# A change to a kernel

A Trainium2 kernel in Tile for eight cores. Each change is traced through the code before it is run; then its result is given, and at the end why.

## The reference

~~~python
import numpy as np
import jax
import jax.numpy as jnp
def _softmax(x, axis=-1):
    return jax.nn.softmax(x, axis=axis)
def _gelu(x):
    return jax.nn.gelu(x, approximate=True)
def _silu(x):
    return jax.nn.silu(x)
def _sigmoid(x):
    return jax.nn.sigmoid(x)
def _layernorm(x, axis=-1, eps=1e-05):
    m = jnp.mean(x, axis=axis, keepdims=True)
    v = jnp.var(x, axis=axis, keepdims=True)
    return (x - m) / jnp.sqrt(v + eps)
def _scatter_add(tgt, idx, src, axis=0):
    return tgt.at[idx].add(src)
def _segment_sum(src, seg, n):
    return jax.ops.segment_sum(src, seg, n)
kernel_name = 'mk_seq_postln_d1_jaxref_r8_e421c1'
def setup_float32(seed: int=0):
    np.random.seed(seed)
    _w = jnp.asarray
    def _L0_attn_setup():
        import jax, jax.numpy as jnp
        import numpy as np
        NEG_INF = -1e+30
        def rotary_pos_emb(x):
            B, T, H, D = x.shape
            exponents = (jnp.arange(0, D, 2)[:D // 2] // D).astype(jnp.float32)
            freqs = 1.0 / jnp.power(jnp.float32(1000.0), exponents)
            theta = jnp.arange(T, dtype=jnp.float32)[:, None] * freqs[None, :]
            cos = jnp.cos(theta)[None, :, None, :]
            sin = jnp.sin(theta)[None, :, None, :]
            xr = x.astype(jnp.float32).reshape(B, T, H, D // 2, 2)
            x0, x1 = (xr[..., 0], xr[..., 1])
            out = jnp.stack([x0 * cos - x1 * sin, x0 * sin + x1 * cos], axis=-1)
            return out.reshape(B, T, H, D).astype(x.dtype)
        def attention_fwd(x, wq, wk, wv, wo, n_heads=32):
            B, T, C = x.shape
            hd = C // n_heads
            xq = (x @ wq.T).reshape(B, T, n_heads, hd)
            xk = (x @ wk.T).reshape(B, T, n_heads, hd)
            xv = (x @ wv.T).reshape(B, T, n_heads, hd)
            xq = rotary_pos_emb(xq)
            xk = rotary_pos_emb(xk)
            scale = hd ** (-0.5)
            scores = jnp.einsum('bqhd,bkhd->bhqk', xq, xk) * scale
            causal = jnp.tril(jnp.ones((T, T), dtype=bool))
            scores = jnp.where(causal[None, None], scores, NEG_INF)
            probs = jax.nn.softmax(scores.astype(jnp.float32), axis=-1).astype(xq.dtype)
            out = jnp.einsum('bhqk,bkhd->bqhd', probs, xv).reshape(B, T, C)
            return out @ wo.T
        key = jax.random.key(0)
        ks = jax.random.split(key, 5)
        B, T, C = (2, 256, 512)
        s = 0.02
        return {'x': jax.random.normal(ks[0], (B, T, C), jnp.float32), 'wq': jax.random.normal(ks[1], (C, C), jnp.float32) * s, 'wk': jax.random.normal(ks[2], (C, C), jnp.float32) * s, 'wv': jax.random.normal(ks[3], (C, C), jnp.float32) * s, 'wo': jax.random.normal(ks[4], (C, C), jnp.float32) * s}
    _L0_attn_in = _L0_attn_setup()
    def _L0_ffn_setup():
        import jax, jax.numpy as jnp
        import numpy as np
        HIDDEN = 512
        INTER = 1376
        def _ternary_quantize(w):
            scale = jnp.mean(jnp.abs(w))
            return jnp.clip(jnp.round(w / scale), -1.0, 1.0) * scale
        key = jax.random.key(0)
        kx, kg, ku, kd = jax.random.split(key, 4)
        x = jax.random.normal(kx, (2, 256, HIDDEN), dtype=jnp.float32)
        w_gate = _ternary_quantize(jax.random.normal(kg, (INTER, HIDDEN), dtype=jnp.float32) * 0.02)
        w_up = _ternary_quantize(jax.random.normal(ku, (INTER, HIDDEN), dtype=jnp.float32) * 0.02)
        w_down = _ternary_quantize(jax.random.normal(kd, (HIDDEN, INTER), dtype=jnp.float32) * 0.02)
        return {'x': x, 'w_gate': w_gate, 'w_up': w_up, 'w_down': w_down}
    _L0_ffn_in = _L0_ffn_setup()
    _d = {'L0_attn_x': _L0_attn_in['x'], 'L0_attn_wq': _L0_attn_in['wq'], 'L0_attn_wk': _L0_attn_in['wk'], 'L0_attn_wv': _L0_attn_in['wv'], 'L0_attn_wo': _L0_attn_in['wo'], 'L0_ffn_w_gate': _L0_ffn_in['w_gate'], 'L0_ffn_w_up': _L0_ffn_in['w_up'], 'L0_ffn_w_down': _L0_ffn_in['w_down']}
    _x0 = _d['L0_attn_x']
    _d['L0_attn_x'] = jax.random.normal(jax.random.fold_in(jax.random.key(0), 1), (4, 256, 512), dtype=_x0.dtype)
    del _x0
    return _d
def reference_float32(L0_attn_x, L0_attn_wq, L0_attn_wk, L0_attn_wv, L0_attn_wo, L0_ffn_w_gate, L0_ffn_w_up, L0_ffn_w_down):
    def _L0_attn_ref(x, wq, wk, wv, wo):
        import jax, jax.numpy as jnp
        import numpy as np
        NEG_INF = -1e+30
        def rotary_pos_emb(x):
            B, T, H, D = x.shape
            exponents = (jnp.arange(0, D, 2)[:D // 2] // D).astype(jnp.float32)
            freqs = 1.0 / jnp.power(jnp.float32(1000.0), exponents)
            theta = jnp.arange(T, dtype=jnp.float32)[:, None] * freqs[None, :]
            cos = jnp.cos(theta)[None, :, None, :]
            sin = jnp.sin(theta)[None, :, None, :]
            xr = x.astype(jnp.float32).reshape(B, T, H, D // 2, 2)
            x0, x1 = (xr[..., 0], xr[..., 1])
            out = jnp.stack([x0 * cos - x1 * sin, x0 * sin + x1 * cos], axis=-1)
            return out.reshape(B, T, H, D).astype(x.dtype)
        def attention_fwd(x, wq, wk, wv, wo, n_heads=32):
            B, T, C = x.shape
            hd = C // n_heads
            xq = (x @ wq.T).reshape(B, T, n_heads, hd)
            xk = (x @ wk.T).reshape(B, T, n_heads, hd)
            xv = (x @ wv.T).reshape(B, T, n_heads, hd)
            xq = rotary_pos_emb(xq)
            xk = rotary_pos_emb(xk)
            scale = hd ** (-0.5)
            scores = jnp.einsum('bqhd,bkhd->bhqk', xq, xk) * scale
            causal = jnp.tril(jnp.ones((T, T), dtype=bool))
            scores = jnp.where(causal[None, None], scores, NEG_INF)
            probs = jax.nn.softmax(scores.astype(jnp.float32), axis=-1).astype(xq.dtype)
            out = jnp.einsum('bhqk,bkhd->bqhd', probs, xv).reshape(B, T, C)
            return out @ wo.T
        return attention_fwd(x, wq, wk, wv, wo)
    def _L0_ffn_ref(x, w_gate, w_up, w_down):
        import jax, jax.numpy as jnp
        import numpy as np
        HIDDEN = 512
        INTER = 1376
        def _ternary_quantize(w):
            scale = jnp.mean(jnp.abs(w))
            return jnp.clip(jnp.round(w / scale), -1.0, 1.0) * scale
        xf = x.astype(jnp.float32) / 128.0
        gate = jnp.einsum('bsh,ih->bsi', xf, w_gate)
        up = jnp.einsum('bsh,ih->bsi', xf, w_up)
        inter = jax.nn.silu(gate) * up
        inter_q = jnp.trunc(jnp.clip(inter * 128.0, -128.0, 127.0)).astype(jnp.int8)
        down = jnp.einsum('bsi,hi->bsh', inter_q.astype(jnp.float32), w_down)
        out = jnp.trunc(jnp.clip(down * 128.0, -128.0, 127.0)).astype(jnp.int8)
        return out
    x = L0_attn_x
    x = _layernorm(x + _L0_attn_ref(x, L0_attn_wq, L0_attn_wk, L0_attn_wv, L0_attn_wo), axis=-1)
    x = _layernorm(x + _L0_ffn_ref(x, L0_ffn_w_gate, L0_ffn_w_up, L0_ffn_w_down), axis=-1)
    return x
_drawn_inputs = setup_float32
def setup_float32(seed=0):
    import zlib
    import numpy as np
    out = dict(_drawn_inputs(seed))
    spreads = {}
    factors = {'L0_attn_wq': 8.0, 'L0_attn_wk': 7.902}
    for name, (base, spread) in spreads.items():
        noise = np.random.default_rng([zlib.crc32(name.encode()), seed]).standard_normal(out[name].shape)
        drawn = base * np.exp(spread * noise) if base else spread * noise
        out[name] = jnp.asarray(drawn.astype(out[name].dtype))
    for name, factor in factors.items():
        out[name] = (out[name] * factor).astype(out[name].dtype)
    return out
def setup_inputs():
    return {k: jnp.asarray(v).astype(jnp.bfloat16) for k, v in setup_float32(0).items()}
def reference(**inputs):
    out = reference_float32(**{k: v.astype(jnp.float32) for k, v in inputs.items()})
    return jax.tree.map(lambda v: v.astype(jnp.bfloat16), out)
~~~

## The kernel

This version passes the check below.

~~~python
import numpy as np
import ml_dtypes
from concourse import mybir
import concourse.bass as bass
BF = mybir.dt.bfloat16
F32 = mybir.dt.float32
I8 = mybir.dt.int8
ALU = mybir.AluOpType
ACTF = mybir.ActivationFunctionType
AX = mybir.AxisListType
BIG = -30000.0
CUT = 0.5 - 2.0 ** -17
EPS = 1e-5
INTER = 1376
NBLK = 11
def input_shard_spec():
    return {"L0_attn_x": (("core_a", "core_b"), None, None)}
def _tables():
    t = np.arange(256)
    cs = np.stack([np.cos(t.astype(np.float64)), np.sin(t.astype(np.float64))])
    ktab = np.broadcast_to(cs.reshape(1, 512), (128, 512))
    rows = [np.r_[0:64, 192:256], np.r_[64:128, 128:192]]
    f32_dyn = np.concatenate([np.broadcast_to(0.25 * cs[:, r].reshape(1, 256), (128, 256)) for r in rows], axis=0)
    bf_dyn = []
    for r in rows:
        mask = np.where(np.arange(256)[None, :] <= r[:, None], 0.0, BIG)
        cap = np.empty((128, 128))
        k = np.arange(128)[:, None]
        cap[:, :64] = np.where(k <= r[None, :64], 0.0, BIG)
        cap[:, 64:] = np.where(k + 128 <= r[None, 64:], 0.0, BIG)
        bf_dyn.append(np.concatenate([mask, cap.T], axis=1))
    bf_dyn = np.concatenate(bf_dyn, axis=0)
    eye = np.eye(128)
    R = np.zeros((128, 128))
    for i in range(0, 128, 2):
        R[i, i + 1] = 1
        R[i + 1, i] = -1
    folds = []
    for p in range(2):
        keep = ((np.arange(128) // 16) % 2 == p).astype(float)[None, :]
        for a, b in ((eye, R), (-R, eye)):
            folds += [a * keep, b * keep]
    sel, ssum = np.zeros((2, 128, 128)), np.zeros((2, 128, 128))
    for p in range(2):
        for r in range(4):
            for d in range(16):
                sel[p, 32 * r + d, 32 * r + 16 * p + d] = 1
                ssum[p, 32 * r + 16, 32 * r + 16 * p + d] = 1
    bf_st = np.concatenate([eye, eye[:, 64:]] + folds + [sel[0], sel[1], ssum[0], ssum[1]], axis=1)
    c = lambda a, d: np.ascontiguousarray(a.astype(d))
    return (c(ktab, np.float32), c(f32_dyn, np.float32),
            c(bf_dyn, ml_dtypes.bfloat16), c(bf_st, ml_dtypes.bfloat16))
def kernel(tc, ins, outs):
    nc = tc.nc
    out = outs[0]
    x = ins["L0_attn_x"]
    ktab_n, qtab_n, bfd_n, bfs_n = _tables()
    ktab_d = nc.inline_tensor(ktab_n, name="ktab")
    qtab_d = nc.inline_tensor(qtab_n, name="qtab")
    bfd_d = nc.inline_tensor(bfd_n, name="bfdyn")
    bfs_d = nc.inline_tensor(bfs_n, name="bfst")
    with tc.sbuf_pool(name="sb", bufs=1) as sb, tc.psum_pool(name="ps", bufs=1) as ps:
        half = nc.gpsimd.partition_id() % 2
        bfs = sb.tile([128, 1728], BF, name="bfs")
        ktab = sb.tile([128, 512], F32, name="ktab")
        qtab = sb.tile([128, 256], F32, name="qtab")
        bfd = sb.tile([128, 384], BF, name="bfd")
        xq = sb.tile([128, 512], BF, name="xq")
        xT = sb.tile([128, 4, 256], BF, name="xT")
        wkT = sb.tile([128, 4, 512], BF, name="wkT")
        wqT = sb.tile([128, 4, 512], BF, name="wqT")
        wvT = sb.tile([128, 4, 512], BF, name="wvT")
        woT = sb.tile([128, 4, 512], BF, name="woT")
        wgT = sb.tile([128, 4, INTER], BF, name="wgT")
        wuT = sb.tile([128, 4, INTER], BF, name="wuT")
        wdT = sb.tile([128, NBLK, 512], BF, name="wdT")
        nc.sync.dma_start_transpose(out=xT[:], in_=x[0])
        nc.sync.dma_start_transpose(out=wkT[:], in_=ins["L0_attn_wk"][:, :])
        nc.sync.dma_start_transpose(out=wqT[:], in_=ins["L0_attn_wq"][:, :])
        nc.sync.dma_start_transpose(out=wvT[:], in_=ins["L0_attn_wv"][:, :])
        nc.sync.dma_start_transpose(out=woT[:], in_=ins["L0_attn_wo"][:, :])
        nc.sync.dma_start_transpose(out=wgT[:], in_=ins["L0_ffn_w_gate"][:, :])
        nc.sync.dma_start_transpose(out=wuT[:], in_=ins["L0_ffn_w_up"][:, :])
        wd = ins["L0_ffn_w_down"]
        nc.sync.dma_start_transpose(out=wdT[:, 0:10, :], in_=wd[:, 0:1280])
        nc.sync.dma_start_transpose(out=wdT[:, 10:11, :], in_=wd[:, INTER - 128:INTER])
        nc.scalar.dma_start(out=bfs[:], in_=bfs_d[:, :])
        nc.scalar.dma_start(out=ktab[:], in_=ktab_d[:, :])
        nc.gpsimd.dma_start(out=xq[0:64, :], in_=x[0, bass.ds(half * 64, 64), :])
        nc.gpsimd.dma_start(out=xq[64:128, :], in_=x[0, bass.ds(192 - half * 64, 64), :])
        nc.gpsimd.dma_start(out=qtab[:], in_=qtab_d[bass.ds(half * 128, 128), :])
        nc.gpsimd.dma_start(out=bfd[:], in_=bfd_d[bass.ds(half * 128, 128), :])
        eye, eyeX = bfs[:, 0:128], bfs[:, 0:192]
        fold = [bfs[:, 192 + 128 * i:320 + 128 * i] for i in range(8)]
        sel = [bfs[:, 1216 + 128 * i:1344 + 128 * i] for i in range(2)]
        ssum = [bfs[:, 1472 + 128 * i:1600 + 128 * i] for i in range(2)]
        mask, cap = bfd[:, 0:256], bfd[:, 256:384]
        vS = sb.tile([128, 2, 32, 32], BF, name="vS")
        nc.gpsimd.memset(vS[:, :, :, 16:32], 1.0)
        mhalf = sb.tile([128, 1], F32, name="mhalf")
        nc.gpsimd.memset(mhalf[:], -0.5)
        S = ps.tile([128, 4, 512], F32, name="S")
        T = ps.tile([128, 4, 512], F32, name="T")
        MM = nc.tensor.matmul
        xqT = sb.tile([128, 4, 128], BF, name="xqT")
        xqp = T[:, 3, 0:256].bitcast(BF)
        for k in range(4):
            nc.tensor.transpose(xqp[:, 128 * k:128 * k + 128], xq[:, 128 * k:128 * k + 128], eye)
        nc.scalar.copy(xqT[:].rearrange("p a b -> p (a b)"), xqp)
        kS = sb.tile([128, 4, 2, 256], BF, name="kS")
        q4 = sb.tile([128, 2, 512], BF, name="q4")
        qS = sb.tile([128, 4, 512], BF, name="qS")
        negm = sb.tile([128, 4, 2, 4], BF, name="negm")
        P = sb.tile([128, 32, 192], BF, name="P")
        aP = sb.tile([128, 8, 128], BF, name="aP")
        pq = S[:, 0, :]
        for t in range(4):
            for k in range(4):
                MM(pq[:, 128 * t:128 * t + 128], wqT[:, k, 128 * t:128 * t + 128], xqT[:, k, :],
                   start=(k == 0), stop=(k == 3))
        for i in range(2):
            nc.vector.tensor_mul(q4[:, i, :].rearrange("p (t q) -> p t q", t=4),
                                 pq.rearrange("p (t q) -> p t q", t=4),
                                 qtab[:, 128 * i:128 * i + 128].unsqueeze(1).broadcast_to([128, 4, 128]))
        for i in range(4):
            MM(T[:, i, :], fold[2 * i], q4[:, 0, :], start=True, stop=False)
            MM(T[:, i, :], fold[2 * i + 1], q4[:, 1, :], start=False, stop=True)
            nc.scalar.copy(qS[:, i, :], T[:, i, :])
        def qop(t, p, i, r, c0, c1):
            return qS[32 * r:32 * r + 32, 2 * p + i, 128 * t + c0:128 * t + c1]
        def kop(t, i, r, c0, c1):
            return kS[32 * r:32 * r + 32, t, i, c0:c1]
        for t in range(4):
            pk = T[:, t % 2, 0:256]
            for k in range(4):
                MM(pk, wkT[:, k, 128 * t:128 * t + 128], xT[:, k, :], start=(k == 0), stop=(k == 3))
            nc.vector.tensor_mul(kS[:, t, :, :], pk.unsqueeze(1).broadcast_to([128, 2, 256]),
                                 ktab[:].rearrange("p (a b) -> p a b", a=2))
            for p in range(2):
                o = 256 * p
                for j in range(4):
                    MM(S[:, j, o:o + 256], eye, mask, start=True, stop=False)
                for i in range(2):
                    for j in range(4):
                        MM(S[:, j, o:o + 256], qop(t, p, i, j, 0, 128), kop(t, i, j, 0, 256),
                           start=False, stop=(i == 1))
                nc.vector.tensor_reduce(negm[:, t, p, :], S[:, :, o:o + 256], axis=AX.X,
                                        op=ALU.max, negate=True)
        for b in range(2):
            pv = T[:, 2 + b, :]
            for k in range(4):
                MM(pv, xT[:, k, 128 * b:128 * b + 128], wvT[:, k, :], start=(k == 0), stop=(k == 3))
            nc.scalar.copy(vS[:, b, :, 0:16], pv.rearrange("p (h d) -> p h d", d=16))
        for g in range(8):
            t, p = g // 2, g % 2
            o = 192 * (g % 2)
            for j in range(4):
                MM(T[:, j, o:o + 192], negm[:, t, p, j:j + 1].to_broadcast([128, 128]), eyeX, start=True, stop=False)
            for j in range(4):
                MM(T[:, j, o:o + 256].rearrange("p (a b) -> p a b", a=2)[:, :, 0:64], cap, eye, start=False, stop=False)
            for i in range(2):
                for j in range(4):
                    MM(T[:, j, o:o + 128], kop(t, i, j, 0, 128), qop(t, p, i, j, 0, 128), start=False, stop=False)
                for j in range(4):
                    MM(T[:, j, o + 128:o + 192], kop(t, i, j, 128, 256), qop(t, p, i, j, 64, 128), start=False, stop=(i == 1))
            Pg = P[:, 4 * g:4 * g + 4, :]
            nc.scalar.activation(Pg, T[:, :, o:o + 192], ACTF.Exp)
            pa = T[:, g % 4, 384:512]
            for j in range(4):
                h = 8 * t + 2 * j + p
                r = slice(32 * j, 32 * j + 32)
                MM(pa[r, :], vS[:, 0, h, :], P[:, 4 * g + j, 0:128], start=True, stop=False)
                MM(pa[r, 64:128], vS[:, 1, h, :], P[:, 4 * g + j, 128:192], start=False, stop=True)
            nc.scalar.copy(aP[:, g, :], pa)
        num = S[:, 0, :].rearrange("p (a b) -> p a b", a=4)
        den = S[:, 1, :].rearrange("p (a b) -> p a b", a=4)
        for p in range(2):
            MM(num, sel[p], aP[:, p::2, :], start=(p == 0), stop=(p == 1))
            MM(den, ssum[p], aP[:, p::2, :], start=(p == 0), stop=(p == 1))
        rden = sb.tile([128, 4, 128], F32, name="rden")
        aT = sb.tile([128, 4, 128], BF, name="aT")
        nc.vector.reciprocal(rden[:], den)
        nc.vector.tensor_mul(aT[:], num, rden[:])
        po = S[:, 2, :]
        for k in range(4):
            MM(po, aT[:, k, :], woT[:, k, :], start=(k == 0), stop=(k == 3))
        def layernorm(y, dsts, nm):
            st = sb.tile([128, 6], F32, name=nm + "st")
            mv = sb.tile([128, 2], F32, name=nm + "mv")
            ve = sb.tile([128, 1], F32, name=nm + "ve")
            rs = sb.tile([128, 1], F32, name=nm + "rs")
            nc.vector.bn_stats(st[:], y)
            nc.vector.bn_aggr(mv[:], st[:])
            nc.gpsimd.tensor_scalar(ve[:], mv[:, 1:2], EPS, None, ALU.add)
            nc.gpsimd.tensor_tensor(rs[:], ve[:], mhalf[:], ALU.pow)
            for d in dsts:
                nc.vector.tensor_scalar(d, y, mv[:, 0:1], rs[:], ALU.subtract, ALU.mult)
        y1 = sb.tile([128, 512], F32, name="y1")
        hb = sb.tile([128, 512], BF, name="hb")
        hf = sb.tile([128, 512], F32, name="hf")
        nc.vector.tensor_add(y1[:], po, xq[:])
        layernorm(y1[:], [hb[:], hf[:]], "l1")
        hp = S[:, 3, 0:256].bitcast(BF)
        hT = sb.tile([128, 4, 128], BF, name="hT")
        for k in range(4):
            nc.tensor.transpose(hp[:, 128 * k:128 * k + 128], hb[:, 128 * k:128 * k + 128], eye)
        nc.scalar.copy(hT[:].rearrange("p a b -> p (a b)"), hp)
        qb = sb.tile([128, NBLK, 128], BF, name="qb")
        pd = S[:, 3, :]
        groups = [(0, 4), (4, 8), (8, 11)]
        for gi, (b0, b1) in enumerate(groups):
            w = 128 * (b1 - b0)
            pg = T[:, 2 * (gi % 2), :]
            pu = T[:, 2 * (gi % 2) + 1, :]
            for b in range(b0, b1):
                c0 = 128 * b if b < 10 else INTER - 128
                sl = slice(128 * (b - b0), 128 * (b - b0) + 128)
                for k in range(4):
                    MM(pg[:, sl], wgT[:, k, c0:c0 + 128], hT[:, k, :], start=(k == 0), stop=(k == 3))
                for k in range(4):
                    MM(pu[:, sl], wuT[:, k, c0:c0 + 128], hT[:, k, :], start=(k == 0), stop=(k == 3))
            s = sb.tile([128, 512], F32, name=f"s{gi}")
            v = sb.tile([128, 512], F32, name=f"v{gi}")
            cl = sb.tile([128, 512], F32, name=f"cl{gi}")
            q8 = sb.tile([128, 512], I8, name=f"q8{gi}")
            nc.scalar.activation(s[:, :w], pg[:, :w], ACTF.Silu, scale=1.0 / 128)
            nc.vector.tensor_mul(v[:, :w], pu[:, :w], s[:, :w])
            nc.vector.tensor_scalar(cl[:, :w], v[:, :w], CUT, -CUT, ALU.min, ALU.max)
            nc.vector.tensor_sub(q8[:, :w], v[:, :w], cl[:, :w])
            nc.scalar.mul(qb[:, b0:b1, :].rearrange("p a b -> p (a b)"), q8[:, :w], 128.0)
        nc.gpsimd.memset(qb[0:32, 10, :], 0.0)
        for b in range(NBLK):
            MM(pd, qb[:, b, :], wdT[:, b, :], start=(b == 0), stop=(b == NBLK - 1))
        c2 = sb.tile([128, 512], F32, name="c2")
        q2 = sb.tile([128, 512], I8, name="q2")
        y2 = sb.tile([128, 512], F32, name="y2")
        ob = sb.tile([128, 512], BF, name="ob")
        nc.vector.tensor_scalar(c2[:], pd, CUT, -CUT, ALU.min, ALU.max)
        nc.vector.tensor_sub(q2[:], pd, c2[:])
        nc.vector.tensor_add(y2[:], hf[:], q2[:])
        layernorm(y2[:], [ob[:]], "l2")
        every = sb.tile([128, 8, 512], BF, name="every")
        with tc.collective(replica_groups=[list(range(8))], shared_outs=[every[:]], sems=1) as cc:
            (recv,) = cc.sems
            cc.remote_dma_broadcast_einops(every[:], ob[:], remote_sem=recv, repeat="R p f -> S p R f")
            cc.wait_inc(recv, 16, acquire=[every[:]])
        ev = every[:].rearrange("p (b h) c -> p h b c", h=2)
        od = out.rearrange("b (q p) c -> q p b c", p=64)
        for h in range(2):
            nc.sync.dma_start(out=od[h], in_=ev[0:64, h])
            nc.scalar.dma_start(out=od[3 - h], in_=ev[64:128, h])
~~~

## The check

Each version is built for the chip and then run in the instruction-level simulator with its race detector on. The run must end, and the outputs must be finite and agree with the reference within bounds. A version can fail by a data race, a semaphore race, a deadlock, NaN or inf, wrong values, a read of memory that it has not written, or a refusal by the build. The simulator fills memory that was never written with NaN and refuses most reads of bytes that still belong to an earlier tile. Tile gives a tile its slot at its first write; tiles of one tag take their slots in the order in which the code first writes them, while other ready work may be reordered; a deadlock over slots is found when the kernel is built.

## Change 1, to the kernel above

~~~diff
--- before.py
+++ after.py
@@ -13,184 +13,216 @@
 EPS = 1e-5
 INTER = 1376
 NBLK = 11
+BANK = 2048
 def input_shard_spec():
     return {"L0_attn_x": (("core_a", "core_b"), None, None)}
+def _bits(a):
+    return np.ascontiguousarray(a.astype(np.float32)).view(ml_dtypes.bfloat16)
 def _tables():
-    t = np.arange(256)
-    cs = np.stack([np.cos(t.astype(np.float64)), np.sin(t.astype(np.float64))])
-    ktab = np.broadcast_to(cs.reshape(1, 512), (128, 512))
-    rows = [np.r_[0:64, 192:256], np.r_[64:128, 128:192]]
-    f32_dyn = np.concatenate([np.broadcast_to(0.25 * cs[:, r].reshape(1, 256), (128, 256)) for r in rows], axis=0)
-    bf_dyn = []
-    for r in rows:
-        mask = np.where(np.arange(256)[None, :] <= r[:, None], 0.0, BIG)
-        cap = np.empty((128, 128))
-        k = np.arange(128)[:, None]
-        cap[:, :64] = np.where(k <= r[None, :64], 0.0, BIG)
-        cap[:, 64:] = np.where(k + 128 <= r[None, 64:], 0.0, BIG)
-        bf_dyn.append(np.concatenate([mask, cap.T], axis=1))
-    bf_dyn = np.concatenate(bf_dyn, axis=0)
+    t = np.arange(256).astype(np.float64)
+    cs = np.stack([np.cos(t), np.sin(t)], axis=1)
     eye = np.eye(128)
-    R = np.zeros((128, 128))
-    for i in range(0, 128, 2):
-        R[i, i + 1] = 1
-        R[i + 1, i] = -1
-    folds = []
-    for p in range(2):
-        keep = ((np.arange(128) // 16) % 2 == p).astype(float)[None, :]
-        for a, b in ((eye, R), (-R, eye)):
-            folds += [a * keep, b * keep]
-    sel, ssum = np.zeros((2, 128, 128)), np.zeros((2, 128, 128))
-    for p in range(2):
-        for r in range(4):
-            for d in range(16):
-                sel[p, 32 * r + d, 32 * r + 16 * p + d] = 1
-                ssum[p, 32 * r + 16, 32 * r + 16 * p + d] = 1
-    bf_st = np.concatenate([eye, eye[:, 64:]] + folds + [sel[0], sel[1], ssum[0], ssum[1]], axis=1)
-    c = lambda a, d: np.ascontiguousarray(a.astype(d))
-    return (c(ktab, np.float32), c(f32_dyn, np.float32),
-            c(bf_dyn, ml_dtypes.bfloat16), c(bf_st, ml_dtypes.bfloat16))
+    pm = ((np.arange(128)[:, None] // 16) % 2 == np.arange(2)[None, :]).astype(float)
+    st_f32 = np.concatenate([cs[:128], cs[128:], pm], axis=1)
+    static = np.concatenate([eye.astype(ml_dtypes.bfloat16), eye[:, :64].astype(ml_dtypes.bfloat16),
+                             _bits(st_f32)], axis=1)
+    dyn = []
+    for h in range(2):
+        qa, qb = 64 * h + np.arange(64), 192 - 64 * h + np.arange(64)
+        q = np.r_[qb, qa]
+        k = np.arange(128)
+        diag = np.concatenate([np.where(k[None, :] + 128 <= qb[:, None], 0.0, BIG),
+                               np.where(k[None, :] <= qa[:, None], 0.0, BIG)], axis=0)
+        dyn.append(np.concatenate([diag.astype(ml_dtypes.bfloat16), _bits(0.25 * cs[q])], axis=1))
+    return np.ascontiguousarray(static), np.ascontiguousarray(np.concatenate(dyn, axis=0))
 def kernel(tc, ins, outs):
     nc = tc.nc
     out = outs[0]
     x = ins["L0_attn_x"]
-    ktab_n, qtab_n, bfd_n, bfs_n = _tables()
-    ktab_d = nc.inline_tensor(ktab_n, name="ktab")
-    qtab_d = nc.inline_tensor(qtab_n, name="qtab")
-    bfd_d = nc.inline_tensor(bfd_n, name="bfdyn")
-    bfs_d = nc.inline_tensor(bfs_n, name="bfst")
+    st_n, dy_n = _tables()
+    st_d = nc.inline_tensor(st_n, name="tabstatic")
+    dy_d = nc.inline_tensor(dy_n, name="tabcore")
+    MM = nc.tensor.matmul
     with tc.sbuf_pool(name="sb", bufs=1) as sb, tc.psum_pool(name="ps", bufs=1) as ps:
+        def bank(b, n=1, name=None, dt=F32):
+            return ps.tile([128, n, 512 if dt == F32 else 1024], dt, offset=b * BANK, name=name)
         half = nc.gpsimd.partition_id() % 2
-        bfs = sb.tile([128, 1728], BF, name="bfs")
-        ktab = sb.tile([128, 512], F32, name="ktab")
-        qtab = sb.tile([128, 256], F32, name="qtab")
-        bfd = sb.tile([128, 384], BF, name="bfd")
+        st = sb.tile([128, 204], BF, name="st")
+        dy = sb.tile([128, 132], BF, name="dy")
         xq = sb.tile([128, 512], BF, name="xq")
         xT = sb.tile([128, 4, 256], BF, name="xT")
-        wkT = sb.tile([128, 4, 512], BF, name="wkT")
+        wkT = [sb.tile([128, 2, 512], BF, name=f"wkT{i}") for i in range(2)]
         wqT = sb.tile([128, 4, 512], BF, name="wqT")
         wvT = sb.tile([128, 4, 512], BF, name="wvT")
         woT = sb.tile([128, 4, 512], BF, name="woT")
         wgT = sb.tile([128, 4, INTER], BF, name="wgT")
         wuT = sb.tile([128, 4, INTER], BF, name="wuT")
         wdT = sb.tile([128, NBLK, 512], BF, name="wdT")
+        warm = sb.tile([128, 512], BF, name="warm")
+        nc.vector.memset(warm[:], 0.0)
+        wk = ins["L0_attn_wk"]
+        wd = ins["L0_ffn_w_down"]
         nc.sync.dma_start_transpose(out=xT[:], in_=x[0])
-        nc.sync.dma_start_transpose(out=wkT[:], in_=ins["L0_attn_wk"][:, :])
+        for i in range(2):
+            nc.sync.dma_start_transpose(out=wkT[i][:], in_=wk[:, 256 * i:256 * i + 256])
         nc.sync.dma_start_transpose(out=wqT[:], in_=ins["L0_attn_wq"][:, :])
         nc.sync.dma_start_transpose(out=wvT[:], in_=ins["L0_attn_wv"][:, :])
         nc.sync.dma_start_transpose(out=woT[:], in_=ins["L0_attn_wo"][:, :])
         nc.sync.dma_start_transpose(out=wgT[:], in_=ins["L0_ffn_w_gate"][:, :])
         nc.sync.dma_start_transpose(out=wuT[:], in_=ins["L0_ffn_w_up"][:, :])
-        wd = ins["L0_ffn_w_down"]
         nc.sync.dma_start_transpose(out=wdT[:, 0:10, :], in_=wd[:, 0:1280])
         nc.sync.dma_start_transpose(out=wdT[:, 10:11, :], in_=wd[:, INTER - 128:INTER])
-        nc.scalar.dma_start(out=bfs[:], in_=bfs_d[:, :])
-        nc.scalar.dma_start(out=ktab[:], in_=ktab_d[:, :])
-        nc.gpsimd.dma_start(out=xq[0:64, :], in_=x[0, bass.ds(half * 64, 64), :])
-        nc.gpsimd.dma_start(out=xq[64:128, :], in_=x[0, bass.ds(192 - half * 64, 64), :])
-        nc.gpsimd.dma_start(out=qtab[:], in_=qtab_d[bass.ds(half * 128, 128), :])
-        nc.gpsimd.dma_start(out=bfd[:], in_=bfd_d[bass.ds(half * 128, 128), :])
-        eye, eyeX = bfs[:, 0:128], bfs[:, 0:192]
-        fold = [bfs[:, 192 + 128 * i:320 + 128 * i] for i in range(8)]
-        sel = [bfs[:, 1216 + 128 * i:1344 + 128 * i] for i in range(2)]
-        ssum = [bfs[:, 1472 + 128 * i:1600 + 128 * i] for i in range(2)]
-        mask, cap = bfd[:, 0:256], bfd[:, 256:384]
-        vS = sb.tile([128, 2, 32, 32], BF, name="vS")
-        nc.gpsimd.memset(vS[:, :, :, 16:32], 1.0)
+        nc.scalar.dma_start(out=st[:], in_=st_d[:, :])
+        nc.gpsimd.dma_start(out=xq[0:64, :], in_=x[0, bass.ds(192 - half * 64, 64), :])
+        nc.gpsimd.dma_start(out=xq[64:128, :], in_=x[0, bass.ds(half * 64, 64), :])
+        nc.gpsimd.dma_start(out=dy[:], in_=dy_d[bass.ds(half * 128, 128), :])
+        eye, eyeX = st[:, 0:128], st[:, 0:192]
+        sf = st[:, 192:204].bitcast(F32)
+        pmask = [sf[:, 4:5], sf[:, 5:6]]
+        diag = dy[:, 0:128]
+        qcs = dy[:, 128:132].bitcast(F32)
+        vS = sb.tile([128, 2, 32, 17], BF, name="vS")
+        P = [sb.tile([128, 4, 256], BF, name=f"P{g}") for g in range(8)]
         mhalf = sb.tile([128, 1], F32, name="mhalf")
+        nc.gpsimd.memset(vS[:, :, :, 16:17], 1.0)
         nc.gpsimd.memset(mhalf[:], -0.5)
-        S = ps.tile([128, 4, 512], F32, name="S")
-        T = ps.tile([128, 4, 512], F32, name="T")
-        MM = nc.tensor.matmul
+        for g in range(8):
+            nc.gpsimd.memset(P[g][:, :, 192:256], 0.0)
+        wm = bank(0, name="wm")
+        for i in range(9):
+            MM(wm[:, 0, :], warm[:, 0:128], warm[:], start=True, stop=True)
         xqT = sb.tile([128, 4, 128], BF, name="xqT")
-        xqp = T[:, 3, 0:256].bitcast(BF)
+        kr = [sb.tile([128, 512], BF, name=f"kr{b}") for b in range(2)]
+        kt = [sb.tile([128, 512], F32, name=f"kt{b}") for b in range(2)]
+        qr = sb.tile([128, 512], BF, name="qr")
+        qt = sb.tile([128, 512], F32, name="qt")
+        kS = [sb.tile([128, 4, 128], BF, name=f"kS{b}") for b in range(2)]
+        qS = [sb.tile([128, 4, 128], BF, name=f"qS{p}") for p in range(2)]
+        def rope(pk, tmp, dst, cos, sin):
+            nc.scalar.mul(tmp[:], pk, sin)
+            pe = pk.rearrange("p (i e) -> p i e", e=2)
+            te = tmp[:].rearrange("p (i e) -> p i e", e=2)
+            de = dst[:].rearrange("p (i e) -> p i e", e=2)
+            nc.vector.scalar_tensor_tensor(de[:, :, 0], pe[:, :, 0], cos, te[:, :, 1], ALU.mult, ALU.subtract)
+            nc.vector.scalar_tensor_tensor(de[:, :, 1], pe[:, :, 1], cos, te[:, :, 0], ALU.mult, ALU.add)
+        pk = [bank(4 + b, name=f"pk{b}")[:, 0, :] for b in range(2)]
+        for i in range(2):
+            for b in range(2):
+                for k in range(2):
+                    MM(pk[b], xT[:, 2 * i + k, 128 * b:128 * b + 128], wkT[i][:, k, :],
+                       start=(i == 0 and k == 0), stop=(i == 1 and k == 1))
+        for b in range(2):
+            rope(pk[b], kt[b], kr[b], sf[:, 2 * b:2 * b + 1], sf[:, 2 * b + 1:2 * b + 2])
+        xqp = bank(7, name="xqp", dt=BF)[:, 0, 0:512]
         for k in range(4):
             nc.tensor.transpose(xqp[:, 128 * k:128 * k + 128], xq[:, 128 * k:128 * k + 128], eye)
-        nc.scalar.copy(xqT[:].rearrange("p a b -> p (a b)"), xqp)
-        kS = sb.tile([128, 4, 2, 256], BF, name="kS")
-        q4 = sb.tile([128, 2, 512], BF, name="q4")
-        qS = sb.tile([128, 4, 512], BF, name="qS")
-        negm = sb.tile([128, 4, 2, 4], BF, name="negm")
-        P = sb.tile([128, 32, 192], BF, name="P")
-        aP = sb.tile([128, 8, 128], BF, name="aP")
-        pq = S[:, 0, :]
+        nc.vector.tensor_copy(xqT[:].rearrange("p a b -> p (a b)"), xqp)
+        pq = bank(6, name="pq")[:, 0, :]
+        for k in range(4):
+            MM(pq, xqT[:, k, :], wqT[:, k, :], start=(k == 0), stop=(k == 3))
+        rope(pq, qt, qr, qcs[:, 0:1], qcs[:, 1:2])
+        for b in range(2):
+            kp = bank(4 + b, name=f"kp{b}", dt=BF)[:, 0, 0:512]
+            for t in range(4):
+                nc.tensor.transpose(kp[:, 128 * t:128 * t + 128], kr[b][:, 128 * t:128 * t + 128], eye)
+            nc.scalar.copy(kS[b][:].rearrange("p a b -> p (a b)"), kp)
+        qp = bank(7, name="qp", dt=BF)[:, 0, 0:512]
         for t in range(4):
-            for k in range(4):
-                MM(pq[:, 128 * t:128 * t + 128], wqT[:, k, 128 * t:128 * t + 128], xqT[:, k, :],
-                   start=(k == 0), stop=(k == 3))
-        for i in range(2):
-            nc.vector.tensor_mul(q4[:, i, :].rearrange("p (t q) -> p t q", t=4),
-                                 pq.rearrange("p (t q) -> p t q", t=4),
-                                 qtab[:, 128 * i:128 * i + 128].unsqueeze(1).broadcast_to([128, 4, 128]))
-        for i in range(4):
-            MM(T[:, i, :], fold[2 * i], q4[:, 0, :], start=True, stop=False)
-            MM(T[:, i, :], fold[2 * i + 1], q4[:, 1, :], start=False, stop=True)
-            nc.scalar.copy(qS[:, i, :], T[:, i, :])
-        def qop(t, p, i, r, c0, c1):
-            return qS[32 * r:32 * r + 32, 2 * p + i, 128 * t + c0:128 * t + c1]
-        def kop(t, i, r, c0, c1):
-            return kS[32 * r:32 * r + 32, t, i, c0:c1]
-        for t in range(4):
-            pk = T[:, t % 2, 0:256]
-            for k in range(4):
-                MM(pk, wkT[:, k, 128 * t:128 * t + 128], xT[:, k, :], start=(k == 0), stop=(k == 3))
-            nc.vector.tensor_mul(kS[:, t, :, :], pk.unsqueeze(1).broadcast_to([128, 2, 256]),
-                                 ktab[:].rearrange("p (a b) -> p a b", a=2))
-            for p in range(2):
-                o = 256 * p
-                for j in range(4):
-                    MM(S[:, j, o:o + 256], eye, mask, start=True, stop=False)
-                for i in range(2):
-                    for j in range(4):
-                        MM(S[:, j, o:o + 256], qop(t, p, i, j, 0, 128), kop(t, i, j, 0, 256),
-                           start=False, stop=(i == 1))
-                nc.vector.tensor_reduce(negm[:, t, p, :], S[:, :, o:o + 256], axis=AX.X,
-                                        op=ALU.max, negate=True)
-        for b in range(2):
-            pv = T[:, 2 + b, :]
+            nc.tensor.transpose(qp[:, 128 * t:128 * t + 128], qr[:, 128 * t:128 * t + 128], eye)
+        nc.scalar.mul(qS[0][:].rearrange("p a b -> p (a b)"), qp, pmask[0])
+        nc.vector.tensor_scalar(qS[1][:].rearrange("p a b -> p (a b)"), qp, pmask[1], None, ALU.mult)
+        def vproj(b):
+            pv = bank(4 + b, name=f"pv{b}")[:, 0, :]
             for k in range(4):
                 MM(pv, xT[:, k, 128 * b:128 * b + 128], wvT[:, k, :], start=(k == 0), stop=(k == 3))
             nc.scalar.copy(vS[:, b, :, 0:16], pv.rearrange("p (h d) -> p h d", d=16))
+        S = [bank(2 * s, 2, name=f"S{s}") for s in range(2)]
+        negm = [sb.tile([128, 4], BF, name=f"negm{g}") for g in range(8)]
+        for s in range(2):
+            nc.vector.memset(S[s][64:128].rearrange("p r (a c) -> p r a c", a=2)[:, :, :, 0:128], BIG)
+        def smax(g):
+            t, s = g // 2, g % 2
+            for rr in range(2):
+                for p in range(2):
+                    MM(S[s][:, rr, 256 * p + 128:256 * p + 256], eye, diag,
+                       start=(p == 0), stop=False, skip_group_check=True)
+            for p in range(2):
+                for rr in range(2):
+                    r = slice(64 * s + 32 * rr, 64 * s + 32 * rr + 32)
+                    o = 256 * p
+                    MM(S[s][0:64, rr, o:o + 128], qS[p][r, t, 0:64], kS[0][r, t, :],
+                       start=False, stop=True, skip_group_check=True)
+                    MM(S[s][64:128, rr, o + 128:o + 256], qS[p][r, t, 64:128], kS[0][r, t, :],
+                       start=False, stop=True, skip_group_check=True)
+                    MM(S[s][0:64, rr, o + 128:o + 256], qS[p][r, t, 0:64], kS[1][r, t, :],
+                       start=False, stop=True, skip_group_check=True)
+            nc.vector.tensor_reduce(negm[g][:].rearrange("p (r a) -> p r a", r=2),
+                                    S[s][:].rearrange("p r (a c) -> p r a c", a=2),
+                                    axis=AX.X, op=ALU.max, negate=True)
+        T = {}
+        def score(g):
+            t, s = g // 2, g % 2
+            T[g] = bank(4 + 2 * s, 2, name=f"T{g}")
+            for rr in range(2):
+                for p in range(2):
+                    o = 192 * p
+                    MM(T[g][:, rr, o:o + 192], negm[g][:, 2 * rr + p:2 * rr + p + 1].to_broadcast([128, 128]),
+                       eyeX, start=(p == 0), stop=False, skip_group_check=True)
+            for rr in range(2):
+                for p in range(2):
+                    o = 192 * p
+                    MM(T[g][:, rr, o + 64:o + 192], diag, st[:, 64:192], start=False, stop=False, skip_group_check=True)
+            for p in range(2):
+                for rr in range(2):
+                    r = slice(64 * s + 32 * rr, 64 * s + 32 * rr + 32)
+                    o = 192 * p
+                    MM(T[g][:, rr, o:o + 128], kS[0][r, t, :], qS[p][r, t, :],
+                       start=False, stop=True, skip_group_check=True)
+                    MM(T[g][:, rr, o + 128:o + 192], kS[1][r, t, :], qS[p][r, t, 0:64],
+                       start=False, stop=True, skip_group_check=True)
+            nc.scalar.activation(P[g][:, :, 0:192].rearrange("p (r a) c -> p r a c", r=2),
+                                 T[g][:, :, 0:384].rearrange("p r (a c) -> p r a c", a=2), ACTF.Exp)
+        rsum = sb.tile([128, 32], F32, name="rsum")
+        an = [sb.tile([128, 128], BF, name=f"an{t}") for t in range(4)]
+        aT = [sb.tile([128, 128], BF, name=f"aT{t}") for t in range(4)]
+        def pvmul(g):
+            t, s = g // 2, g % 2
+            o = T[g][:, 0, 384:452].rearrange("p (h d) -> p h d", d=17)
+            for j in range(4):
+                for b in range(2):
+                    MM(o[:, j, :], P[g][:, j, 128 * b:128 * b + 128], vS[:, b, 4 * g + j, :],
+                       start=(j == 0 and b == 0), stop=(b == 1), skip_group_check=True)
+            rs = rsum[:, 4 * g:4 * g + 4]
+            nc.vector.reciprocal(rs.unsqueeze(2), o[:, :, 16:17])
+            nc.vector.tensor_mul(an[t][:, 64 * s:64 * s + 64].rearrange("p (h d) -> p h d", d=16),
+                                 o[:, :, 0:16], rs.unsqueeze(2).broadcast_to([128, 4, 16]))
+        smax(0)
+        smax(1)
+        vproj(0)
+        vproj(1)
         for g in range(8):
-            t, p = g // 2, g % 2
-            o = 192 * (g % 2)
-            for j in range(4):
-                MM(T[:, j, o:o + 192], negm[:, t, p, j:j + 1].to_broadcast([128, 128]), eyeX, start=True, stop=False)
-            for j in range(4):
-                MM(T[:, j, o:o + 256].rearrange("p (a b) -> p a b", a=2)[:, :, 0:64], cap, eye, start=False, stop=False)
-            for i in range(2):
-                for j in range(4):
-                    MM(T[:, j, o:o + 128], kop(t, i, j, 0, 128), qop(t, p, i, j, 0, 128), start=False, stop=False)
-                for j in range(4):
-                    MM(T[:, j, o + 128:o + 192], kop(t, i, j, 128, 256), qop(t, p, i, j, 64, 128), start=False, stop=(i == 1))
-            Pg = P[:, 4 * g:4 * g + 4, :]
-            nc.scalar.activation(Pg, T[:, :, o:o + 192], ACTF.Exp)
-            pa = T[:, g % 4, 384:512]
-            for j in range(4):
-                h = 8 * t + 2 * j + p
-                r = slice(32 * j, 32 * j + 32)
-                MM(pa[r, :], vS[:, 0, h, :], P[:, 4 * g + j, 0:128], start=True, stop=False)
-                MM(pa[r, 64:128], vS[:, 1, h, :], P[:, 4 * g + j, 128:192], start=False, stop=True)
-            nc.scalar.copy(aP[:, g, :], pa)
-        num = S[:, 0, :].rearrange("p (a b) -> p a b", a=4)
-        den = S[:, 1, :].rearrange("p (a b) -> p a b", a=4)
-        for p in range(2):
-            MM(num, sel[p], aP[:, p::2, :], start=(p == 0), stop=(p == 1))
-            MM(den, ssum[p], aP[:, p::2, :], start=(p == 0), stop=(p == 1))
-        rden = sb.tile([128, 4, 128], F32, name="rden")
-        aT = sb.tile([128, 4, 128], BF, name="aT")
-        nc.vector.reciprocal(rden[:], den)
-        nc.vector.tensor_mul(aT[:], num, rden[:])
-        po = S[:, 2, :]
-        for k in range(4):
-            MM(po, aT[:, k, :], woT[:, k, :], start=(k == 0), stop=(k == 3))
+            score(g)
+            if g + 2 < 8:
+                smax(g + 2)
+            if g >= 1:
+                pvmul(g - 1)
+        pvmul(7)
+        scr = sb.tile([128, 1], F32, name="scr")
+        nc.scalar.activation(scr[:], P[7][:, 3, 191:192], ACTF.Silu)
+        for t in range(4):
+            ap = bank(t % 2, name=f"ap{t}", dt=BF)[:, 0, 0:128]
+            nc.tensor.transpose(ap, an[t][:], eye)
+            nc.vector.tensor_copy(aT[t][:], ap)
+        po = bank(2, name="po")[:, 0, :]
+        for k in range(4):
+            MM(po, aT[k][:], woT[:, k, :], start=(k == 0), stop=(k == 3))
         def layernorm(y, dsts, nm):
-            st = sb.tile([128, 6], F32, name=nm + "st")
+            bs = sb.tile([128, 6], F32, name=nm + "st")
             mv = sb.tile([128, 2], F32, name=nm + "mv")
             ve = sb.tile([128, 1], F32, name=nm + "ve")
             rs = sb.tile([128, 1], F32, name=nm + "rs")
-            nc.vector.bn_stats(st[:], y)
-            nc.vector.bn_aggr(mv[:], st[:])
+            nc.vector.bn_stats(bs[:], y)
+            nc.vector.bn_aggr(mv[:], bs[:])
             nc.gpsimd.tensor_scalar(ve[:], mv[:, 1:2], EPS, None, ALU.add)
             nc.gpsimd.tensor_tensor(rs[:], ve[:], mhalf[:], ALU.pow)
             for d in dsts:
@@ -200,37 +232,42 @@
         hf = sb.tile([128, 512], F32, name="hf")
         nc.vector.tensor_add(y1[:], po, xq[:])
         layernorm(y1[:], [hb[:], hf[:]], "l1")
-        hp = S[:, 3, 0:256].bitcast(BF)
+        hp = bank(3, name="hp", dt=BF)[:, 0, 0:512]
         hT = sb.tile([128, 4, 128], BF, name="hT")
         for k in range(4):
             nc.tensor.transpose(hp[:, 128 * k:128 * k + 128], hb[:, 128 * k:128 * k + 128], eye)
         nc.scalar.copy(hT[:].rearrange("p a b -> p (a b)"), hp)
-        qb = sb.tile([128, NBLK, 128], BF, name="qb")
-        pd = S[:, 3, :]
-        groups = [(0, 4), (4, 8), (8, 11)]
+        qb = [sb.tile([128, 4, 128], BF, name=f"qb{i}") for i in range(4)]
+        groups = [(0, 4), (4, 8), (8, 10), (10, 11)]
+        gub = [(4, 5), (6, 7), (0, 1), (2, 2)]
         for gi, (b0, b1) in enumerate(groups):
             w = 128 * (b1 - b0)
-            pg = T[:, 2 * (gi % 2), :]
-            pu = T[:, 2 * (gi % 2) + 1, :]
-            for b in range(b0, b1):
-                c0 = 128 * b if b < 10 else INTER - 128
-                sl = slice(128 * (b - b0), 128 * (b - b0) + 128)
-                for k in range(4):
-                    MM(pg[:, sl], wgT[:, k, c0:c0 + 128], hT[:, k, :], start=(k == 0), stop=(k == 3))
-                for k in range(4):
-                    MM(pu[:, sl], wuT[:, k, c0:c0 + 128], hT[:, k, :], start=(k == 0), stop=(k == 3))
+            if gi < 3:
+                pg = bank(gub[gi][0], name=f"pg{gi}")[:, 0, 0:w]
+                pu = bank(gub[gi][1], name=f"pu{gi}")[:, 0, 0:w]
+            else:
+                both = bank(2, name="pgu")[:, 0, :]
+                pg, pu = both[:, 0:w], both[:, 256:256 + w]
+            for ps_, wt in ((pg, wgT), (pu, wuT)):
+                for b in range(b0, b1):
+                    c0 = 128 * b if b < 10 else INTER - 128
+                    sl = slice(128 * (b - b0), 128 * (b - b0) + 128)
+                    for k in range(4):
+                        MM(ps_[:, sl], wt[:, k, c0:c0 + 128], hT[:, k, :], start=(k == 0), stop=(k == 3))
             s = sb.tile([128, 512], F32, name=f"s{gi}")
             v = sb.tile([128, 512], F32, name=f"v{gi}")
             cl = sb.tile([128, 512], F32, name=f"cl{gi}")
             q8 = sb.tile([128, 512], I8, name=f"q8{gi}")
-            nc.scalar.activation(s[:, :w], pg[:, :w], ACTF.Silu, scale=1.0 / 128)
-            nc.vector.tensor_mul(v[:, :w], pu[:, :w], s[:, :w])
+            nc.scalar.activation(s[:, :w], pg, ACTF.Silu, scale=1.0 / 128)
+            nc.vector.tensor_mul(v[:, :w], pu, s[:, :w])
             nc.vector.tensor_scalar(cl[:, :w], v[:, :w], CUT, -CUT, ALU.min, ALU.max)
             nc.vector.tensor_sub(q8[:, :w], v[:, :w], cl[:, :w])
-            nc.scalar.mul(qb[:, b0:b1, :].rearrange("p a b -> p (a b)"), q8[:, :w], 128.0)
-        nc.gpsimd.memset(qb[0:32, 10, :], 0.0)
-        for b in range(NBLK):
-            MM(pd, qb[:, b, :], wdT[:, b, :], start=(b == 0), stop=(b == NBLK - 1))
+            nc.scalar.mul(qb[gi][:, 0:b1 - b0, :].rearrange("p a b -> p (a b)"), q8[:, :w], 128.0)
+        nc.gpsimd.memset(qb[3][0:32, 0, :], 0.0)
+        pd = bank(3, name="pd")[:, 0, :]
+        for gi, (b0, b1) in enumerate(groups):
+            for b in range(b0, b1):
+                MM(pd, qb[gi][:, b - b0, :], wdT[:, b, :], start=(b == 0), stop=(b == NBLK - 1))
         c2 = sb.tile([128, 512], F32, name="c2")
         q2 = sb.tile([128, 512], I8, name="q2")
         y2 = sb.tile([128, 512], F32, name="y2")
@@ -247,5 +284,5 @@
         ev = every[:].rearrange("p (b h) c -> p h b c", h=2)
         od = out.rearrange("b (q p) c -> q p b c", p=64)
         for h in range(2):
-            nc.sync.dma_start(out=od[h], in_=ev[0:64, h])
-            nc.scalar.dma_start(out=od[3 - h], in_=ev[64:128, h])
+            nc.sync.dma_start(out=od[3 - h], in_=ev[0:64, h])
+            nc.scalar.dma_start(out=od[h], in_=ev[64:128, h])
~~~

### Trace

1. Hunks in order.
 - Tables: two bf16 tables, f32 words packed as bf16 pairs; static is 128+64+12=204 wide, per-core is 128+4=132.
 - `bank(b, n)`: PSUM tiles at fixed offsets. wm 0, S0 0-1, S1 2-3, pk/kp/pv 4 and 5, pq 6, xqp/qp 7, T even 4-5, T odd 6-7, ap 0/1, po 2, hp/pd 3, FFN (4,5),(6,7),(0,1),(2,2).
 - Loads: wk split in two, query halves swapped, warm-up matmuls.
 - Rope on token rows, then transposes; parity masks replace the folds.
 - smax/score/pvmul pipeline over g=0..7; P is 256 wide, vS 17 wide.
 - FFN in four groups; output halves swapped.

2. Tables. `cs[:128], cs[128:], pm` gives columns cos0, sin0, cos1, sin1, pm0, pm1. `sf[:, 2 * b:2 * b + 1]` is the cosine and `2 * b + 1` the sine; `sf[:, 4:5]` and `5:6` are the parities. The bitcasts start at byte 384 and byte 256, both 4-byte aligned. Some low halves may look like bf16 NaN, but these loads are plain same-dtype copies and every consumer uses the F32 view. Whether a checker inspects a copied word at bf16 is not visible in the code; this stays a small risk.

3. Rope. The reference exponent `arange // D` is 0, so theta is t for every pair. The code computes even = x0·cos − x1·sin and odd = x1·cos + x0·sin, matching it. Each `scalar_tensor_tensor` has one PSUM tensor (pe) and one SBUF tensor (te), so the one-PSUM-input rule holds. The query table carries 0.25 = 16^-0.5.

4. K projection. Do the wk halves contract over the right channels? `wkT[i][p,k,o]` is wk[o, 256i+128k+p], and the matching lhsT is `xT[:, 2 * i + k, ...]`. Start falls at i=0,k=0 and stop at i=1,k=1; the interleaved b groups use banks 4 and 5, so neither start clears the other's bits.

5. Query order. Rows 0:64 come from `192 - half * 64` (block 3−h), rows 64:128 from `half * 64`. `q = np.r_[qb, qa]` and diag's halves use that order. The final stores send `ev[0:64]` to `od[3 - h]` and `ev[64:128]` to `od[h]`; consistent.

6. smax(0): t=0, s=0, banks 0-1. The memset puts BIG on partitions 64-127, columns 0:128 of each 256. The p=0 diag matmul has start=True, clearing bits across its bank and writing columns 128:256. The p=1 matmul finds clear bits at 384:512 and overwrites. Then rows 0:64, columns 0:128 have clear bits and are overwritten with kS[0]; rows 64:128, columns 128:256 add kS[0] to diag; rows 0:64, columns 128:256 add kS[1].
 Does start wipe the memset? The Trainium skill's PSUM page states that first_mm clears bits and not data, per bank and written quadrants. The 64-row writes to columns 0:128 touch quadrants 0-1 only, so columns 0:128 in quadrants 2-3 keep BIG. smax(6) finds them still BIG. The reduction therefore reads only written bytes.

7. Row tiles. In bank rr of S[s], every K=32 matmul uses row tile 64s+32rr, one per bank; the other rr has another bank. In T[g] the same. The two 64-row outputs are column tiles at 0 and 64. The full-height matmuls before them share rows with any tile. The PSUM page's collision between different row tiles in a bank does not arise.

8. Heads. Rows 64s+32rr of block t hold two heads; masking by parity p selects 8t+4s+2rr+p = 4g+2rr+p. negm is indexed 2rr+p, P's `(r a)` view gives j=2rr+p, and vS uses 4g+j. For g=7: head 28+j; the last is 31.

9. score. negm through eyeX puts −max[q] at columns 0:128 and again for q 0:64. The mask uses `st[:, 64:192]`: eye columns 64:128, then 0:64. So columns 64:128 get diag of qa against key block 0, and columns 128:192 diag of qb against key block 1. Exp writes P columns 0:192; 192:256 come from the gpsimd memset in SBUF. All 256 columns read by pvmul are written.

10. pvmul(0). Output is columns 384:452 of T[0]'s first bank, beyond the scores' 384. Only j=0,b=0 starts; it clears the bits, j=1..3 at b=0 overwrite, and b=1 accumulates. Could that start hurt unread scores? It needs P[g], hence Exp over the scores has ended. Column 16 holds the sum of probabilities from the vS ones; vS columns 0:16 and 16:17 are both written. Reciprocal and multiply each read one PSUM tensor.

11. Bank reuse. T[2] takes banks 4-5 after pvmul(0), issued in the g=1 iteration; T[3] after pvmul(1) at g=2; T[7] after pvmul(5) at g=6. Next, pv0/pv1 and T[0] share banks 4-5: if T[0] were given them before pv, pvmul(0) would wait on vS and vS on pv. The code writes vproj(0), vproj(1) before score(0), and T[0] depends on the whole query chain and reduction, while the matmuls of pv read only xT and wvT, whose load is queued directly after wqT. In the written order no cycle exists; a reordering of distinct tiles remains the main open question.
 ap0/ap1 follow S[0], ap2/ap3 follow the copies of ap0/ap1. po and hp follow S[1]. FFN banks 4-7 follow T[6], T[7]; banks 0-1 follow ap; bank 2 follows the y1 addition; pd follows hT's copy. Each later tile needs data derived from the earlier one's readers or comes after them in code.

12. Attention output. an[t] columns 64s+16j+d are head 8t+4s+j; the transpose gives the channels of woT[:, t]. The bf16 transposes have unit step and even length, legal by the PSUM page. The Silu on `P[7][:, 3, 191:192]` reads a written column, and its result is unused.

13. FFN. The last group has pg at 0:128 and pu at 256:384 of bank 2; pg finishes before pu's first start, which clears bits only. The zeroed `qb[3][0:32, 0, :]` follows the scalar write on the same tile and covers the 32 duplicated channels 1248-1279. pd sums blocks 0..10 with start at 0 and stop at 10.

14. Space. Weights, P, FFN temporaries and `every` total around 125 KB per partition, far under the limit. PSUM is exactly eight banks at most at once.

15. Weighing: no certain fault was found. The riskiest new access is the reduction over BIG bytes surviving first_mm, closed by bits-only clearing with matmuls on columns 0:128 limited to rows 0:64. Next is the fixed-offset sharing of banks 4-5, closed by code order and the later readiness of T[0]. Forecast: the version should pass, with a residual chance of a slot deadlock.

Verdict before the run: it passes the check (chance of passing: 77 in 100).

### Result

The version produced NaN or inf.

~~~text
concourse.bass_interp.WorkerFailure: Worker process crashed during simulation: 1 (exit code 1), 2 (exit code 1), 4 (exit code 1), 6 (exit code 1), 7 (exit code 1), 8 (exit code 1)
Worker 1 raised bass_rust.NonfiniteError: tabstatic has 3 nan elements, 0.011488970588235293%
(The other workers' errors are in this exception's `raised`, and on stderr.)
~~~

## Trying a fix

The message rejects `tabstatic`: 3 NaN elements, 0.011488970588235293% of its 128 × 204 = 26112 bf16 elements; it does not print which ones. Step 2 saw the mechanism but left it as a small risk. `_bits` views each float32 word as two bf16 values. The upper half of a finite cosine or sine is finite, but the lower half is arbitrary mantissa bits, and an all-ones exponent with a nonzero fraction there is a bf16 NaN. `eye` and the 0/1 `pm` contribute none. Change 1's `_bits(st_f32)` sets this off; `_bits(0.25 * cs[q])` makes the same slip in `tabcore`. A repair needs tables whose declared dtype matches their values. Separate float32 tables supply that for both and keep every trigonometric bit, while rounding words would alter the data.

~~~diff
--- before.py
+++ after.py
@@ -17,6 +17,4 @@
 def input_shard_spec():
     return {"L0_attn_x": (("core_a", "core_b"), None, None)}
-def _bits(a):
-    return np.ascontiguousarray(a.astype(np.float32)).view(ml_dtypes.bfloat16)
 def _tables():
     t = np.arange(256).astype(np.float64)
@@ -25,7 +23,6 @@
     pm = ((np.arange(128)[:, None] // 16) % 2 == np.arange(2)[None, :]).astype(float)
     st_f32 = np.concatenate([cs[:128], cs[128:], pm], axis=1)
-    static = np.concatenate([eye.astype(ml_dtypes.bfloat16), eye[:, :64].astype(ml_dtypes.bfloat16),
-                             _bits(st_f32)], axis=1)
-    dyn = []
+    static = np.concatenate([eye, eye[:, :64]], axis=1)
+    dyn, dyn_f32 = [], []
     for h in range(2):
         qa, qb = 64 * h + np.arange(64), 192 - 64 * h + np.arange(64)
@@ -34,13 +31,19 @@
         diag = np.concatenate([np.where(k[None, :] + 128 <= qb[:, None], 0.0, BIG),
                                np.where(k[None, :] <= qa[:, None], 0.0, BIG)], axis=0)
-        dyn.append(np.concatenate([diag.astype(ml_dtypes.bfloat16), _bits(0.25 * cs[q])], axis=1))
-    return np.ascontiguousarray(static), np.ascontiguousarray(np.concatenate(dyn, axis=0))
+        dyn.append(diag)
+        dyn_f32.append(0.25 * cs[q])
+    c = lambda a, d: np.ascontiguousarray(a.astype(d))
+    return (c(static, ml_dtypes.bfloat16), c(st_f32, np.float32),
+            c(np.concatenate(dyn, axis=0), ml_dtypes.bfloat16),
+            c(np.concatenate(dyn_f32, axis=0), np.float32))
 def kernel(tc, ins, outs):
     nc = tc.nc
     out = outs[0]
     x = ins["L0_attn_x"]
-    st_n, dy_n = _tables()
+    st_n, sf_n, dy_n, qcs_n = _tables()
     st_d = nc.inline_tensor(st_n, name="tabstatic")
     dy_d = nc.inline_tensor(dy_n, name="tabcore")
+    sf_d = nc.inline_tensor(sf_n, name="tabstaticf")
+    qcs_d = nc.inline_tensor(qcs_n, name="tabcoref")
     MM = nc.tensor.matmul
     with tc.sbuf_pool(name="sb", bufs=1) as sb, tc.psum_pool(name="ps", bufs=1) as ps:
@@ -48,6 +51,8 @@
             return ps.tile([128, n, 512 if dt == F32 else 1024], dt, offset=b * BANK, name=name)
         half = nc.gpsimd.partition_id() % 2
-        st = sb.tile([128, 204], BF, name="st")
-        dy = sb.tile([128, 132], BF, name="dy")
+        st = sb.tile([128, 192], BF, name="st")
+        sf = sb.tile([128, 6], F32, name="sf")
+        dy = sb.tile([128, 128], BF, name="dy")
+        qcs = sb.tile([128, 2], F32, name="qcs")
         xq = sb.tile([128, 512], BF, name="xq")
         xT = sb.tile([128, 4, 256], BF, name="xT")
@@ -74,12 +79,12 @@
         nc.sync.dma_start_transpose(out=wdT[:, 10:11, :], in_=wd[:, INTER - 128:INTER])
         nc.scalar.dma_start(out=st[:], in_=st_d[:, :])
+        nc.scalar.dma_start(out=sf[:], in_=sf_d[:, :])
         nc.gpsimd.dma_start(out=xq[0:64, :], in_=x[0, bass.ds(192 - half * 64, 64), :])
         nc.gpsimd.dma_start(out=xq[64:128, :], in_=x[0, bass.ds(half * 64, 64), :])
         nc.gpsimd.dma_start(out=dy[:], in_=dy_d[bass.ds(half * 128, 128), :])
+        nc.gpsimd.dma_start(out=qcs[:], in_=qcs_d[bass.ds(half * 128, 128), :])
         eye, eyeX = st[:, 0:128], st[:, 0:192]
-        sf = st[:, 192:204].bitcast(F32)
         pmask = [sf[:, 4:5], sf[:, 5:6]]
         diag = dy[:, 0:128]
-        qcs = dy[:, 128:132].bitcast(F32)
         vS = sb.tile([128, 2, 32, 17], BF, name="vS")
         P = [sb.tile([128, 4, 256], BF, name=f"P{g}") for g in range(8)]
~~~

Both bf16 tables then hold only 0, 1 and `BIG`, and both float32 tables only finite numbers, so no declared element is NaN. Two small tiles and two loads are added, in the same form as the earlier kernel's table loads, and the column indices of `sf` and `qcs` are unchanged. The remaining risk lies in what the early stop hid: PSUM bytes kept across `start`, the shared banks and the output bounds. Chance of passing: 80 in 100.

The patched version passed the check.

The run confirms that the check accepts the two float32 tables, and the hidden risks that the forecast named did not fail it; the patched version was not run on a chip. The same values reach the same instructions, so the patch quiets the check. It gives up one packed load per table for two more loads. "A repair needs tables whose declared dtype matches their values" is too strong: bf16 pairs stored in finite float32 words would also do.

## Why change 1 failed

The rule that decides the case is that the source a plain DMA load reads is judged for finiteness in the dtype of the view through which it is read; the load `nc.scalar.dma_start(out=st[:], in_=st_d[:, :])` takes no bitcast, so it reads `tabstatic` as bf16. Before the change, `ktab` and `qtab` were declared float32, and the bf16 tables held only 0, 1, -1 and `BIG`, so no declared element could be NaN.

On a chip only the checker objects: the loads are plain same-dtype copies, and every use of those words goes through the F32 view.

The trace in hindsight. Step 2 is the one that went wrong. It saw that "Some low halves may look like bf16 NaN" and then left it as "a small risk", because every consumer uses the F32 view and the code does not show whether a checker inspects the words at bf16. It did no count, and step 15 then left this risk out of its weighing and named others as the riskiest.

The printed code allowed a count. A low half has 65536 patterns, of which 254 are a bf16 NaN, about one in 258. `_bits(st_f32)` puts 512 fp32 cosines and sines under a bf16 declaration, and all but the exact 1 and 0 of t = 0 are irrational before rounding. If their low halves are taken as evenly spread, about two NaNs are expected, and a table wholly free of them had a chance of only about one in seven. The check lists NaN or inf as a failure, which made the dtype of the view through which the load reads the table the thing to settle.

Step 14's figure of about 125 KB is off: the weights, P, the FFN temporaries with `qb`, and `every` come to about 105 KB per partition, and all the printed SBUF tiles together to roughly 140 KB, still far under the limit. Step 11's residual worry about a slot deadlock over banks 4 and 5 is not borne out, because the patched version keeps those lines and passes.

To carry over. When a table packs fp32 words into a tensor declared bf16, count how many low halves can be bf16 NaN patterns, because this simulator judges what a plain load reads in the dtype of its view, and a load without a bitcast reads the table as bf16; keeping the fp32 values in a table declared fp32 leaves them finite with every bit intact.
